# A change to a kernel

A Trainium2 kernel in raw Bass. Each change is traced through the code before it is run; then its result is given, and at the end why.

## The inputs

From the reference program:

~~~python
kernel_name = 'mk_conv_seq_d2_conv_nhwc512_r2_5fb94e'
~~~

The reference program's inputs, by name, type and shape:

~~~text
x: float32 [4, 32, 32, 256]
L0_conv_ln_g: float32 [256]
L0_conv_ln_b: float32 [256]
L0_conv_wq: float32 [256, 256]
L0_conv_bq: float32 [256]
L0_conv_wv: float32 [256, 256]
L0_conv_bv: float32 [256]
L0_conv_dw_w: float32 [256, 1, 7, 7]
L0_conv_dw_b: float32 [256]
L0_conv_pw_w: float32 [2, 256, 1, 1]
L0_conv_mq_w: float32 [256, 256]
L0_conv_mq_b: float32 [256]
L0_conv_mk_w: float32 [256, 256]
L0_conv_mk_b: float32 [256]
L0_conv_mv_w: float32 [256, 256]
L0_conv_mv_b: float32 [256]
L0_conv_mo_w: float32 [256, 256]
L0_conv_mo_b: float32 [256]
L0_conv_mlp_w: float32 [256, 256]
L0_conv_mlp_b: float32 [256]
L1_conv_w_theta: float32 [256, 32]
L1_conv_b_theta: float32 [32]
L1_conv_w_phi: float32 [256, 32]
L1_conv_b_phi: float32 [32]
L1_conv_w_g: float32 [256, 128]
L1_conv_b_g: float32 [128]
L1_conv_w_o: float32 [128, 256]
L1_conv_b_o: float32 [256]
L1_conv_sigma: float32 []
~~~

## The kernel

This version passes the check below. Parts that the changes do not touch are left out, as marked.

~~~python
from contextlib import ExitStack
import numpy as np
import concourse.bass as bass
from concourse import mybir
F32 = mybir.dt.float32
F32R = mybir.dt.float32r
I32 = mybir.dt.int32
ALU = mybir.AluOpType
ACT = mybir.ActivationFunctionType
AX = mybir.AxisListType
P = 128
B, H, W, C = 4, 32, 32, 256
HW = H * W
NT = HW // P
CB = C // P
R, KS = 2, 7
HG_, WG_ = H // R, W // R
S_ = HG_ * WG_
# ... lines 19 to 22 left out
NJ = HW // C
# ... lines 24 to 28 left out
UNITS = NHG * NJ
STEPS = UNITS + 3
NEWTON = 3
RSQRT_STEPS = 3 + 3 * NEWTON
# ... lines 33 to 40 left out
K_M32 = K_YP + NT
K_N = K_M32 + 32
def shape_constants():
    k = np.zeros((P, K_N), np.float32)
    p = np.arange(P)
    k[:, K_ID:K_ID + P] = np.eye(P)
    ref_x = (np.arange(WG_, dtype=np.float32) + np.float32(0.5)) * np.float32(2.0 / WG_) - np.float32(1.0)
    ref_y = (np.arange(HG_, dtype=np.float32) + np.float32(0.5)) * np.float32(2.0 / HG_) - np.float32(1.0)
    k[:, K_REF:K_REF + S_] = np.repeat(ref_x, HG_)[None]
    k[:, K_REF + S_:K_REF + 2 * S_] = np.tile(ref_y, WG_)[None]
    k[:, K_XP] = -(p % W)
    for t in range(NT):
        k[:, K_YP + t] = -((P // W) * t + p // W)
# ... lines 54 to 67 stand in the diff
        self.uses = {key: n for n, key in enumerate(uses)}
        assert len(self.uses) == len(uses)
    def full(self, b, key):
        return b * len(self.uses) + (self.uses[key] + 2)
    def empty(self, b, key):
        return b * len(self.uses) + (self.uses[key] + 1)
    def done(self, b, key):
        return b * len(self.uses) + (self.uses[key] + 2)
class Use:
    def __init__(self, tile, filled, drained, before):
        self.tile, self.filled, self.drained = tile, filled, drained
        self.empty = before + 1
        self.full = before + 2
        self.done = before + 2
class Ring:
    def __init__(self, tiles, filled, drained, first, body, last, held=None):
        self.filled, self.drained = filled, drained
        self.tiles = tiles
        self.bank, holds, k = {}, {}, 0
        for key, _ in body:
            holds = {bank: until for bank, until in holds.items() if until != key}
            while k in holds:
                k = (k + 1) % len(tiles)
            self.bank[key] = k
            if key in (held or {}):
                holds[k] = held[key]
            k = (k + 1) % len(tiles)
        self.segments = {"first": first, "body": body, "last": last}
        self.delta = dict(body)
    def count(self, segment, k, until=None):
        order = self.segments[segment]
        return sum(self.bank[key] == k for key, _ in (order if until is None else order[:order.index(until)]))
    def turns_before(self, turn, k):
        if isinstance(turn, int) and turn == 0:
            return 0
        return (turn - 1) * self.count("body", k) + self.count("first", k)
    def make(self, k, before):
        return Use(self.tiles[k], self.filled[k], self.drained[k], before)
    def use(self, key, image):
        k = self.bank[key]
        turn, delta = image - self.delta[key], self.delta[key]
        if isinstance(image, int):
# ... lines 110 to 113 left out
            segment = "first" if turn == 0 else "last" if turn == B - 1 else "body"
# ... lines 115 to 117 left out
    def previous(self, key, image):
        k = self.bank[key]
        if isinstance(image, int):
            return self.make(k, -1) if image == 0 else self.use(key, image - 1)
        entry = (key, self.delta[key])
        after = min(self.count(segment, k) - self.count(segment, k, entry) for segment in ("first", "body")
                    if entry in self.segments[segment])
        return self.make(k, self.turns_before(image - self.delta[key], k) - after)
def build(nc, a, out):
    x_rows = a["x"].rearrange("b h w c -> b (h w) c")
    out_rows = out.rearrange("b h w c -> b (h w) c")
    ctx = ExitStack()
    with ctx:
        def sb(name, shape, dt=F32):
            return ctx.enter_context(nc.sbuf_tensor(name, shape, dt))
        def sem(name):
            return ctx.enter_context(nc.semaphore(name))
# ... lines 135 to 137 left out
        wq = sb("wq", [P, CB, C])
        w_qh = sb("w_qh", [P, CB, C])
        w_kh = sb("w_kh", [P, CB, C])
        w_vh = sb("w_vh", [P, CB, C])
        mo = sb("mo", [P, CB, C])
        mlp = sb("mlp", [P, CB, C])
        w_tp = sb("w_tp", [P, CB, 2 * C8])
        w_g = sb("w_g", [P, CB, C2])
# ... lines 146 to 161 left out
        pw_all = sb("pw_all", [P, CB, 2, P])
        conv_w = sb("conv_w", [P, 8, 2, KS, 32])
        ones = sb("ones", [P, 32])
        xa = sb("xa", [P, NT, C])
        xln = sb("xln", [P, NT, C])
        hat = xln
        qpad = sb("qpad", [P, CB, 2, PLANE, PADW])
        cstack = sb("cstack", [P, 4, CROWS, PADW])
        gel = sb("gel", [P, CB, S_])
        pos = sb("pos", [P, 2, S_])
        hat_x = sb("hat_x", [P, S_])
        samp = sb("samp", [P, CB, C])
# ... lines 174 to 179 left out
        st1 = sb("st1", [P, NT, 6])
        mv1 = sb("mv1", [P, NT, 2])
        rs1 = sb("rs1", [P, 4, NT])
        k_st = sb("k_st", [P, HQ, NHG, S_], F32R)
        q_st = sb("q_st", [P, NH, HW], F32R)
        vh = sb("vh", [P, 2, C])
# ... lines 186 to 193 left out
        xb = sb("xb", [P, 2, NJ, C])
        z = sb("z", [P, 2, NJ, C])
        zn = sb("zn", [P, 2, NJ, C])
        mid = zn
        st2 = sb("st2", [P, NT, 6])
        mv2 = sb("mv2", [P, NT, 2])
        rs2 = sb("rs2", [P, 4, NT])
        zt = sb("zt", [P, CB, HW])
# ... lines 202 to 206 left out
        rd1 = sb("rd1", [P, NT])
# ... lines 208 to 218 left out
        mvb_all = zt[:, 1, 0:C]
        vec_rows = zt[0:N_ROWS, 1, C:C + 3 * P].rearrange("p (n c) -> p n c", n=3)
        dw_g = zt[:, 1, 640:640 + 16 * KS].rearrange("p (k h x) -> p k h x", k=8, h=2)
        ps_s = ctx.enter_context(nc.psum_tensor("ps_s", [P, 4, S_], F32))
        ps_t = ctx.enter_context(nc.psum_tensor("ps_t", [P, 4, S_], F32))
        ps_v = ctx.enter_context(nc.psum_tensor("ps_v", [P, 2, S_], F32))
        ps_d = [ctx.enter_context(nc.psum_tensor(f"ps_d{k}", [P, 2, S_], F32)) for k in range(3)]
        two = range(2)
# ... lines 227 to 233 stand in the diff
                    5: [("g", lh) for lh in two], 6: [("gt",)], 7: [("mxt1", lh) for lh in two],
                    10: [("ag", lh) for lh in two] + [("den",)] + [("o", cb, jp) for cb in two for jp in two]}
        def keyed(keys, delta):
            return [(key, delta) for key in keys]
        def in_turn(l1, front):
            order = keyed(l1_order[-1] if l1 else [], -1)
            for s in range(STEPS):
                order += keyed([("mxt", s - 1)] if 1 <= s <= UNITS else [], 0)
                if l1 and s == 3:
                    order += keyed(l1_order[s], -1)
                if front:
                    for cb in range(CB):
                        order += keyed(qimg[cb] if s == QIMG_AT[cb] else [], 1)
                        order += keyed([conv[cb]] if s == CONV_AT[cb] else [], 1)
                    order += keyed([("qh", *QUERY_AT[s])] if s in QUERY_AT else [], 1)
                    order += keyed(qh[1] + [("off",)] if s == STEPS - 1 else [], 1)
                if l1 and s != 3:
                    order += keyed(l1_order.get(s, []), -1)
            order += keyed([("z", cb, jp) for cb in two for jp in two], 0)
            order += keyed([("samp",)] if front else [], 1)
            order += keyed([("znt", 0, k) for k in range(CB)], 0)
            order += keyed([("kh",), ("vh",)] if front else [], 1)
# ... lines 256 to 258 left out
        s_units = {s: [("s", s, cb) for cb in two] for s in range(UNITS)}
        t_units = {s: [("t", s - 2, pr) for pr in two] for s in range(2, UNITS + 2)}
        s_l1 = {5 + lh: [("s1", lh)] for lh in two}
        t_l1 = {8 + lh: [("t1", lh)] for lh in two}
        l1_last = keyed([key for s in sorted(l1_order) for key in l1_order[s]], 0)
        ring = Ring(ps_d, [sem(f"dense{k}_filled") for k in range(3)], [sem(f"dense{k}_drained") for k in range(3)],
                    keyed(front_order, 0) + in_turn(False, True), in_turn(True, True), in_turn(True, False) + l1_last,
                    held={("conv", 0): ("qh", 0, 0), ("conv", 1): ("qh", 1, 0)})
        use = ring.use
        s_ring, t_ring = [
            Ring([ps], [sem(f"{name}_filled")], [sem(f"{name}_drained")], score_order(units, {}),
                 score_order(units, l1), score_order(units, l1) + keyed([key for n in sorted(l1) for key in l1[n]], 0))
# ... lines 271 to 278 stand in the diff
        setup_dve = sem("setup_copies")
        setup_pool = sem("setup_fills")
# ... lines 281 to 291 stand in the diff
        conv_in = [signal(f"conv_in{cb}", 4, 16) for cb in range(CB)]
        conv_done = signal("conv_gelu", CB)
        pos_step = signal("pos_step", 3)
        hat_dist = signal("hat_dist", 1 + NT)
        hat_relu = signal("hat_relu", 2)
        hat_done = signal("hat_done", 1)
        k_hi_done = signal("k_hi_done", 1)
        k_in = signal("k_in", 3, 16, credit=True)
        q_hi_done = signal("q_hi_done", NHG * 2)
        q_in = [signal(f"q_in{hg}", 3, 16, credit=True) for hg in range(NHG)]
        max_hi = signal("max_hi", UNITS)
        max_split = signal("max_split", UNITS, credit=True)
        max_in = [signal(f"max_in{k}", UNITS // 2, 16, credit=True) for k in range(2)]
# ... lines 305 to 308 left out
        ln2_stat = signal("ln2_stat", NT, credit=True)
        ln2_aggr = signal("ln2_aggr", NT)
        rsqrt2 = signal("rsqrt2", RSQRT_STEPS, credit=True)
        zn_done = signal("zn_done", NT)
        gelu_done = signal("mlp_gelu", 4)
        y_done = signal("y_done", 2, credit=True)
# ... lines 315 to 320 left out
        max1_split = signal("max1_split", 2, credit=True)
        max1_in = [signal(f"max1_in{k}", 1, 16, credit=True) for k in range(2)]
        rd1_step = signal("rd1_step", 2)
        out_stored = signal("out_stored", 1, 16, credit=True)
        class Loads:
            def __init__(self, name):
                self.sem, self.pairs = sem(name), []
# ... lines 328 to 333 left out
            def start(self, sp):
                for dst, src in self.pairs:
                    sp.dma_start(dst, src).then_inc(self.sem, 16)
            def wait(self, eng):
                eng.wait_ge(self.sem, 16 * len(self.pairs))
        for_q, for_norm, for_conv, for_fused, for_rest = [
            Loads(f"loaded_for_{name}") for name in ("q", "norm", "conv", "fused", "rest")]
        for_q.add(consts[:], a["shape_constants"])
        for_q.add_matrix(wq[:], a["L0_conv_wq"])
# ... lines 343 to 346 left out
        for at, name in ((0, "bq"), (2, "bv"), (4, "mq_b"), (6, "mk_b"), (8, "ln_g"), (10, "ln_b"), (12, "dw_b")):
            for_conv.add(vec_rows[at:at + 2, 0, :], a["L0_conv_" + name].rearrange("(t p) -> t p", p=P))
        for_conv.add(vec_rows[14:18, 0, :], a["L0_conv_pw_w"].rearrange("o (t p) h w -> (o t) (h w p)", p=P))
        for at, name in ((18, "b_theta"), (19, "b_phi")):
            for_conv.add(vec_rows[at:at + 1, 0, 0:C8], a["L1_conv_" + name].rearrange("(a p) -> a p", a=1))
        for_conv.add(vec_rows[20:21, 0, :], a["L1_conv_b_g"].rearrange("(a p) -> a p", a=1))
        dw = a["L0_conv_dw_w"].rearrange("(b c k) o h w -> c b k (o h) w", b=CB, k=4)
        for dy in range(KS):
            hi, g = divmod(dy, 4)
            for cb in range(CB):
# ... lines 357 to 362 left out
        for_rest.add_matrix(mo[:], a["L0_conv_mo_w"])
        for_rest.add_to_all_rows(mob_all[:], a["L0_conv_mo_b"])
        for_rest.add_matrix(mlp[:], a["L0_conv_mlp_w"])
        for_rest.add_to_all_rows(mlpb_all[:], a["L0_conv_mlp_b"])
        for_rest.add_matrix(w_tp[:, :, 0:C8], a["L1_conv_w_theta"])
        for_rest.add_matrix(w_tp[:, :, C8:2 * C8], a["L1_conv_w_phi"])
        for_rest.add_matrix(w_g[:], a["L1_conv_w_g"])
        for_rest.add(w_o[:], a["L1_conv_w_o"])
        for_rest.add_to_all_rows(bo_all[:], a["L1_conv_b_o"])
        for_rest.add(sigma[:], a["L1_conv_sigma"].rearrange("(a c) -> a c", a=1).broadcast_to([P, 1]))
        gates = {n: sem(f"gate_{n}") for n in ("sp", "dve", "pool")}
        def gate(eng, name):
            eng.sem_inc(gates[name], 1)
        def conv_tile(b, cb):
            if isinstance(b, int) and b == 0 and cb:
# ... lines 378 to 384 left out
        def _(sp):
# ... lines 386 to 393 left out
            def load_a(b):
                sp.wait_ge(xln_ready.sem, xln_ready.before(b, 2))
                gate(sp, "sp")
                k = ring.previous(("samp",), b)
                sp.wait_ge(k.drained, k.done)
                gate(sp, "sp")
                sp.dma_start(xa[:], x_rows[b].rearrange("(t p) c -> p t c", p=P)).then_inc(xa_in.sem, 16)
            def load_b(b):
# ... lines 402 to 407 left out
                sp.dma_start(xb[:], x_rows[b].rearrange("(k p j) c -> p k j c", k=2, j=NJ)).then_inc(xb_in.sem, 16)
            def stack_conv(b, cb):
                for jp in range(2):
                    k = use(("qimg", cb, jp), b)
                    sp.wait_ge(k.drained, k.done)
                    gate(sp, "sp")
                if isinstance(b, int) and b == 0:
                    pass
                elif cb:
                    k = use(("conv", 0), b)
# ... lines 418 to 427 left out
            def stack_q(b, hg):
                for jp in range(2):
                    k = use(("qh", hg, jp), b)
                    sp.wait_ge(k.drained, k.done)
                    gate(sp, "sp")
                if not (isinstance(b, int) and b == 0):
                    k = t_ring.use(("t", hg * NJ + NJ - 1, 1), b - 1)
# ... lines 435 to 440 left out
            def stack_k(b):
                k = use(("kh",), b)
# ... lines 443 to 447 left out
            def max_row(b, u):
                hg, j = divmod(u, NJ)
# ... lines 450 to 461 left out
            def store(b):
# ... lines 463 to 467 left out
                sp.dma_start(out_rows[b].rearrange("(k p j) c -> p k j c", k=2, j=NJ), z[:]).then_inc(out_stored.sem, 16)
            def turn(pb, b, nb):
                if nb is not None:
                    load_a(nb)
                stack_k(b)
                load_b(b)
                for s in range(STEPS):
                    if 1 <= s <= UNITS:
                        max_row(b, s - 1)
                    if nb is not None and s == CONV_AT[0] - 1:
                        stack_conv(nb, 0)
                    if nb is not None and s == CONV_AT[1] - 1:
                        stack_conv(nb, 1)
                    if pb is not None and s == 7:
                        max_rows1(pb)
                    if nb is not None and s == 8:
                        stack_q(nb, 0)
                if nb is not None:
# ... lines 486 to 500 stand in the diff
            with sp.Fori(1, B - 1) as b:
                turn(b - 1, b, b + 1)
            turn(B - 2, B - 1, None)
            max_rows1(B - 1)
            store(B - 1)
            sp.wait_ge(out_stored.sem, out_stored.at(B - 1, 1))
        @block.tensor
        def _(pe):
            def turn_weights(w, ps):
                for nt in range(2):
                    for kt in range(2):
                        ins = pe.transpose(ps[:, nt, kt * P:(kt + 1) * P], w[:, kt, nt * P:(nt + 1) * P], ident)
                ins.then_inc(setup_pe, 1)
            def multiply_weights(wt, m, ps):
                for kt in range(2):
                    for nt in range(2):
                        ins = pe.matmul(ps[:, kt, :], wt[:, nt, kt * P:(kt + 1) * P], m[:, nt, :],
# ... lines 518 to 525 stand in the diff
                                       ident[0:N_ROWS, 0:N_ROWS])
                ins.then_inc(setup_pe, 1)
            def setup_queries():
                for_fused.wait(pe)
                turn_weights(t_wv, ps_s[:, 2:4, :])
                pe.wait_ge(setup_dve, D_MKP)
                multiply_weights(t_wqt, t_mqp, ps_t[:, 0:2, :])
                for n, (m, bc) in enumerate(((t_mqp, bq_c), (t_mkp, bv_c))):
# ... lines 534 to 538 left out
            def setup_values():
                pe.wait_ge(setup_dve, D_WVT)
                multiply_weights(t_wvt, t_mkp, ps_t[:, 2:4, :])
                multiply_weights(t_wvt, t_mv, ps_s[:, 0:2, :])
                pe.wait_ge(setup_pool, 6)
                for nt in range(2):
                    ins = pe.matmul(ps_s[:, 2, :], t_bv[:, nt, :], t_mv[:, nt, :], start=nt == 0, stop=nt == 1)
                ins.then_inc(setup_pe, 1)
            def open_bank(key, b):
                k = use(key, b)
                pe.wait_ge(k.drained, k.empty)
                return k.tile
            def close_bank(key, b, ins):
                ins.then_inc(use(key, b).filled, 1)
            def read_by(key, b):
                k = use(key, b)
# ... lines 555 to 562 stand in the diff
                        ins = pe.matmul(ps[:, jj, :], xln[:, t, cb * P:(cb + 1) * P], wq[:, kt, :],
                                        start=kt == 0, stop=kt == 1)
                close_bank(("qimg", cb, jp), b, ins)
            def conv_part(b, cb, hi, shifts):
                if hi == 0 and 0 in shifts:
                    open_bank(("conv", cb), b)
                    pe.wait_ge(conv_in[cb].sem, conv_in[cb].at(b, 4))
                ps = use(("conv", cb), b).tile
# ... lines 571 to 576 left out
                if hi == 1 and KS - 1 in shifts:
                    close_bank(("conv", cb), b, ins)
            def offsets(b):
                ps = open_bank(("off",), b)
                pe.wait_ge(conv_done.sem, conv_done.at(b, CB))
                for o in range(2):
                    for kt in range(CB):
                        ins = pe.matmul(ps[:, o, :], pw_all[:, kt, o, :], gel[:, kt, :], start=kt == 0, stop=kt == 1)
                close_bank(("off",), b, ins)
            def queries(b, hg, jp):
                ps = open_bank(("qh", hg, jp), b)
# ... lines 588 to 591 left out
                close_bank(("qh", hg, jp), b, ins)
            def sample(b):
                ps = open_bank(("samp",), b)
                pe.wait_ge(hat_done.sem, hat_done.at(b, 1))
                for st in range(2):
                    for t in range(NT):
                        ins = pe.matmul(ps[:, st, :], hat[:, t, st * P:(st + 1) * P], xa[:, t, :],
                                        start=t == 0, stop=t == NT - 1)
                close_bank(("samp",), b, ins)
            def keys(b):
                ps = open_bank(("kh",), b)
                read_by(("samp",), b)
                for hg in range(NHG):
                    for st in range(2):
                        ins = pe.matmul(ps[:, hg, :], w_kh[:, st, hg * P:(hg + 1) * P], samp[:, st, :],
                                        start=st == 0, stop=st == 1)
                close_bank(("kh",), b, ins)
            def value_rows(b):
                ps = open_bank(("vh",), b)
                for rb in range(2):
                    for st in range(2):
                        ins = pe.matmul(ps[:, rb, :], samp[:, st, rb * P:(rb + 1) * P], w_vh[:, st, :],
                                        start=st == 0, stop=st == 1)
                close_bank(("vh",), b, ins)
            def scores(b, u, cb):
                hg, j = divmod(u, NJ)
# ... lines 618 to 623 left out
                for h in range(HQ):
                    ins = pe.matmul(ps_s[:, h, :], q_st[0:96, hg * HQ + h, j * S_ + cb * P:j * S_ + (cb + 1) * P],
# ... lines 626 to 634 left out
            def shifted(b, u, pr):
                hg, j = divmod(u, NJ)
# ... lines 637 to 646 left out
            def values(b, u):
                hg = u // NJ
# ... lines 649 to 651 left out
                if u == 0:
                    read_by(("vh",), b)
                for den in range(2):
                    for mt in range(2):
                        for h in range(HQ):
                            hh = hg * HQ + h
                            wt = ones[:] if den else vh[:, mt, hh * HD:(hh + 1) * HD]
# ... lines 659 to 671 left out
            def turn_rows(b, cb):
                for kt in range(CB):
                    ps = open_bank(("znt", cb, kt), b)
                    if kt == 0:
                        pe.wait_ge(zn_done.sem, zn_done.at(b, (cb + 1) * NJ))
                    for j in range(NJ):
# ... lines 678 to 680 left out
            def mlp_rows(b, cb):
                for jp in range(2):
# ... lines 683 to 686 left out
                    for jj in range(2):
                        j = 2 * jp + jj
                        for kt in range(CB):
# ... lines 690 to 692 left out
            def turn_output(b, cb):
                for kt in range(CB):
# ... lines 695 to 697 left out
                    for j in range(NJ):
# ... lines 699 to 701 left out
            def project1(b, name, w, m):
                for lh in range(2):
                    ps = open_bank((name, lh), b)
                    for kt in range(CB):
# ... lines 706 to 716 left out
            def scores1(b, lh):
# ... lines 718 to 724 left out
                for n in range(4):
                    ins = pe.matmul(ps_s[:, n, :], th_st[0:96, lh * 512 + n * P:lh * 512 + (n + 1) * P],
# ... lines 727 to 743 left out
            def attend1(b):
# ... lines 745 to 755 left out
                for mt in range(2):
                    for q in range(4):
                        rows = prob1[:, mt].rearrange("p (cb q r j) -> p q cb j r", cb=2, q=4, j=NJ)[:, q]
# ... lines 759 to 790 left out
            def turn(pb, b, nb):
                front = nb is not None
                if pb is not None:
                    l1_step(pb, -1)
                for s in range(STEPS):
# ... lines 796 to 803 left out
                    if pb is not None and s in (0, 1):
                        l1_step(pb, s)
# ... lines 806 to 809 left out
                    if pb is not None and s == 3:
                        l1_step(pb, s)
                    for cb in range(CB):
                        if front and s == QIMG_AT[cb]:
                            q_image(nb, cb, 0)
                            q_image(nb, cb, 1)
                        if front and s in (CONV_AT[cb], CONV_AT[cb] + 1):
                            conv_part(nb, cb, s - CONV_AT[cb], range(4))
                    if pb is not None and s in (5, 6):
                        scores1(pb, s - 5)
                    if pb is not None and s in (8, 9):
                        shifted1(pb, s - 8)
                    for cb in range(CB):
                        if front and s in (CONV_AT[cb], CONV_AT[cb] + 1):
                            conv_part(nb, cb, s - CONV_AT[cb], range(4, KS))
                    if front and s in QUERY_AT:
                        queries(nb, *QUERY_AT[s])
                    if front and s == STEPS - 1:
# ... lines 828 to 830 left out
                    if pb is not None and s not in (0, 1, 3):
                        l1_step(pb, s)
                project(b, 0)
                project(b, 1)
                if front:
                    sample(nb)
                turn_rows(b, 0)
# ... lines 838 to 847 stand in the diff
                conv_part(0, cb, 0, range(KS))
                conv_part(0, cb, 1, range(KS))
            pe.wait_ge(setup_dve, D_QUERY)
            queries(0, 0, 0)
            queries(0, 0, 1)
            pe.wait_ge(setup_pool, 7)
            offsets(0)
# ... lines 855 to 861 left out
            for_rest.wait(pe)
# ... lines 863 to 874 left out
                if s != 5:
                    l1_step(B - 1, s)
        def await_bank(eng, key, b):
            k = use(key, b)
            eng.wait_ge(k.filled, k.full)
            return k.tile
        def drain(ins, key, b):
# ... lines 882 to 892 stand in the diff
                k = use(("conv", cb), b)
                act.wait_ge(k.drained, k.done)
                act.activation(gel[:, cb, :], gel[:, cb, :], ACT.Gelu).then_inc(conv_done.sem, 1)
            def offset_tanh(b):
                ps = await_bank(act, ("off",), b)
                drain(act.activation(pos[:].rearrange("p a s -> p (a s)"), ps[:].rearrange("p a s -> p (a s)"),
                                     ACT.Tanh), ("off",), b)
            def query_hi(b, hg, jp):
                if hg == 0 and jp == 0:
                    act.wait_ge(k_in.sem, k_in.before(b, 3))
                if hg == 1 and jp == 0:
                    k = use(("conv", 1), b)
                    act.wait_ge(k.filled, k.full)
                ps = await_bank(act, ("qh", hg, jp), b)
                act.activation(q_parts[hg][0][:, jp * 512:(jp + 1) * 512], ps[:].rearrange("p a s -> p (a s)"),
                               ACT.Identity, bias=bqh_c[:, hg:hg + 1]).then_inc(q_hi_done.sem, 1)
            def hats(b):
                act.wait_ge(pos_step.sem, pos_step.at(b, 3))
                act.activation(hat_x[:], pos[:, 1, :], ACT.Abs, bias=consts[:, K_XP:K_XP + 1]).then_inc(hat_dist.sem, 1)
                k = use(("qh", 1, 1), b)
                act.wait_ge(k.filled, k.full)
                for t in range(NT):
                    act.activation(hat[:, t, :], pos[:, 0, :], ACT.Abs,
                                   bias=consts[:, K_YP + t:K_YP + t + 1]).then_inc(hat_dist.sem, 1)
                act.wait_ge(hat_dist.sem, hat_dist.at(b, 1))
                act.activation(hat_x[:], hat_x[:], ACT.Relu, bias=1.0, scale=-1.0).then_inc(hat_relu.sem, 1)
                act.wait_ge(hat_dist.sem, hat_dist.at(b, 1 + NT))
                act.activation(hat[:], hat[:], ACT.Relu, bias=1.0, scale=-1.0).then_inc(hat_relu.sem, 1)
            def sampled(b):
                ps = await_bank(act, ("samp",), b)
                drain(act.activation(samp[:], ps[:], ACT.Copy), ("samp",), b)
            def key_hi(b):
                act.wait_ge(q_in[0].sem, q_in[0].at(b, 3))
                ps = await_bank(act, ("kh",), b)
# ... lines 927 to 944 left out
            def norm_turned(b, cb):
                for kt in range(CB):
# ... lines 947 to 956 left out
            def output_turned(b, cb):
                for kt in range(CB):
                    ps = await_bank(act, ("yt", cb, kt), b)
                    drain(act.activation(
                        zt[:, kt, cb * 512:(cb + 1) * 512].rearrange("p (q j) -> p j q", j=NJ),
# ... lines 962 to 1005 left out
            def turn(pb, b, nb):
                front = nb is not None
                if pb is not None:
                    l1_step(pb, -1)
                for s in range(STEPS):
# ... lines 1011 to 1013 left out
                        exps(b, s - 2)
                    if front and s in QUERY_AT:
                        query_hi(nb, *QUERY_AT[s])
                    if front and s == STEPS - 1:
                        conv_gelu(nb, 0)
                        conv_gelu(nb, 1)
                        query_hi(nb, 1, 0)
# ... lines 1021 to 1027 stand in the diff
                    hats(nb)
                    sampled(nb)
# ... lines 1030 to 1036 stand in the diff
            query_hi(0, 0, 0)
            query_hi(0, 0, 1)
            offset_tanh(0)
            query_hi(0, 1, 0)
            query_hi(0, 1, 1)
            for_q.wait(act)
            hats(0)
            sampled(0)
# ... lines 1045 to 1052 left out
        def _(dve):
# ... lines 1054 to 1057 left out
            def setup_orders():
                for_conv.wait(dve)
                setup_copy(vec_rows[:, 1, :].rearrange("r (d h) -> r d h", h=HQ),
                           vec_rows[:, 0, :].rearrange("r (h d) -> r d h", h=HQ))
                setup_copy(vec_rows[:, 2, :].rearrange("r (k c) -> r k c", k=4),
                           vec_rows[:, 0, :].rearrange("r (c k) -> r k c", k=4))
                dve.wait_ge(setup_pe, 1)
                setup_copy(t_wqt, ps_s[:, 0:2, :])
# ... lines 1066 to 1068 left out
            def setup_queries():
                for_fused.wait(dve)
# ... lines 1071 to 1074 left out
                setup_copy(t_wvt, ps_s[:, 2:4, :])
# ... lines 1076 to 1080 left out
            def setup_values():
# ... lines 1082 to 1084 left out
                setup_copy(w_vh[:], ps_s[:, 0:2, :])
                dve.wait_ge(setup_pe, 8)
                dve.tensor_tensor(bvh_all[:], ps_s[:, 2, :], mvb_all[:], ALU.add).then_inc(setup_dve, 1)
            def rsqrt(sig, b, first, var, w):
                y, t, v = w[:, 1], w[:, 2], w[:, 3]
                n = [first]
                def step(ins):
                    ins.then_inc(sig.sem, 1)
                    n[0] += 1
                    dve.wait_ge(sig.sem, sig.at(b, n[0]))
                step(dve.tensor_scalar(v, var, EPS, None, ALU.add))
                step(dve.tensor_scalar(t.bitcast(I32), v.bitcast(I32), 1, None, ALU.logical_shift_right))
                step(dve.tensor_scalar(y.bitcast(I32), t.bitcast(I32), -1.0, float(0x5F3759DF), ALU.mult, ALU.add))
                for _ in range(NEWTON):
# ... lines 1099 to 1118 stand in the diff
                dve.tensor_tensor(part, part, over_rows(lng_all, NJ), ALU.mult).then_inc(ln1_scaled.sem, 1)
# ... lines 1120 to 1126 stand in the diff
                        gate(dve, "dve")
                ps = await_bank(dve, ("qimg", cb, jp), b)
                drain(dve.tensor_tensor(
                    qpad[:, cb, :, 8 * jp + 2:8 * jp + 10, KS // 2:KS // 2 + W],
                    ps[:].rearrange("p a (r q x) -> p q (a r) x", q=2, x=W),
                    bq_all[:].rearrange("p a (r q x) -> p q (a r) x", q=2, x=W), ALU.add), ("qimg", cb, jp), b)
            def query_lo(b, hg, jp):
                ps = await_bank(dve, ("qh", hg, jp), b)
                hi, lo = [part[:, jp * 512:(jp + 1) * 512] for part in q_parts[hg]]
                dve.wait_ge(q_hi_done.sem, q_hi_done.at(b, 2 * hg + jp + 1))
                drain(dve.scalar_tensor_tensor(lo, ps[:].rearrange("p a s -> p (a s)"), bqh_c[:, hg:hg + 1],
                                               hi.bitcast(F32), ALU.add, ALU.subtract), ("qh", hg, jp), b)
            def conv_out(b, cb):
                ps = await_bank(dve, ("conv", cb), b)
                drain(dve.tensor_scalar(gel[:, cb, :], ps[:, 0, :], dwb_c[:, cb:cb + 1], None, ALU.add), ("conv", cb), b)
            def positions(b):
                k = use(("off",), b)
# ... lines 1144 to 1147 left out
                dve.tensor_scalar(flat, flat, 1.0, float(H // R) / 2.0, ALU.add, ALU.mult).then_inc(pos_step.sem, 1)
                dve.wait_ge(pos_step.sem, pos_step.at(b, 2))
                dve.tensor_scalar(flat, flat, 1.0, 0.5 * (W - 1), ALU.add, ALU.mult).then_inc(pos_step.sem, 1)
            def hats(b):
                dve.wait_ge(hat_relu.sem, hat_relu.at(b, 2))
                dve.tensor_tensor(hat[:], hat[:], hat_x[:].rearrange("p (a s) -> p a s", a=1).broadcast_to([P, NT, S_]),
                                  ALU.mult).then_inc(hat_done.sem, 1)
            def key_lo(b):
                ps = await_bank(dve, ("kh",), b)
# ... lines 1157 to 1160 left out
                drain(ins, ("kh",), b)
            def value_rows(b):
                ps = await_bank(dve, ("vh",), b)
                drain(dve.tensor_tensor(vh[:], ps[:], over_rows(bvh_all, 2), ALU.add), ("vh",), b)
            def maxima(b, u, cb):
# ... lines 1166 to 1171 left out
                dve.tensor_reduce(mx[:, cb, :], ps_s[:], AX.X, ALU.max).then_inc(k.drained, 1)
# ... lines 1173 to 1190 left out
            def normalise(b, u):
                hg, j = divmod(u, NJ)
# ... lines 1193 to 1195 left out
                dve.tensor_tensor(att[:, hg, j * S_:(j + 1) * S_], ps_v[:, 0, :], rden[:],
                                  ALU.mult).then_inc(v_bank.drained, 1)
            def residual(b, blocks):
# ... lines 1199 to 1207 left out
                for cb in blocks:
                    for jp in range(2):
                        k = use(("z", cb, jp), b)
                        dve.wait_ge(k.drained, k.done)
                        for jj in range(2):
                            n = cb * NJ + 2 * jp + jj
                            dve.bn_stats(st2[:, n, :], z[:, cb, 2 * jp + jj, :]).then_inc(ln2_stat.sem, 1)
            def residual_norm(b, blocks):
                first, last = blocks[0] * NJ, (blocks[-1] + 1) * NJ
                dve.wait_ge(ln2_stat.sem, ln2_stat.at(b, last))
                gate(dve, "dve")
                for n in range(first, last):
                    dve.bn_aggr(mv2[:, n, :], st2[:, n, :]).then_inc(ln2_aggr.sem, 1)
                dve.wait_ge(ln2_aggr.sem, ln2_aggr.at(b, last))
                rsqrt(rsqrt2, b, RSQRT_STEPS * (blocks[0] > 0), mv2[:, first:last, 1], rs2[:, :, first:last])
                dve.wait_ge(y_done.sem, y_done.before(b, 2))
                for n in range(first, last):
                    cb, j = divmod(n, NJ)
                    dve.tensor_scalar(zn[:, cb, j, :], z[:, cb, j, :], mv2[:, n, 0:1], rs2[:, 1, n:n + 1],
                                      ALU.subtract, ALU.mult).then_inc(zn_done.sem, 1)
# ... lines 1228 to 1266 left out
            def maxima1(b, lh):
# ... lines 1268 to 1270 left out
                dve.tensor_reduce(mx1[:, lh, :], ps_s[:], AX.X, ALU.max).then_inc(k.drained, 1)
# ... lines 1272 to 1278 left out
            def result(b):
                ps = await_bank(dve, ("den",), b)
                beside = b if isinstance(b, int) and b == B - 1 else b + 1
# ... lines 1282 to 1287 left out
                dve.tensor_scalar(rd1[:], rd1[:], sigma[:], None, ALU.mult).then_inc(rd1_step.sem, 1)
                dve.wait_ge(rd1_step.sem, rd1_step.at(b, 2))
                for cb in range(2):
                    dve.wait_ge(ybo_done.sem, ybo_done.at(b, cb + 1))
                    for jp in range(2):
                        ps = await_bank(dve, ("o", cb, jp), b)
                        for jj in range(2):
                            j = 2 * jp + jj
                            n = cb * NJ + j
                            ins = dve.scalar_tensor_tensor(z[:, cb, j, :], ps[:, jj, :], rd1[:, n:n + 1],
                                                           z[:, cb, j, :], ALU.mult, ALU.add)
# ... lines 1299 to 1305 left out
                    theta_phi(b)
                if s in (5, 6):
                    maxima1(b, s - 5)
                if s == 5:
                    g_rows(b)
                if s == 10:
                    result(b)
# ... lines 1313 to 1319 stand in the diff
                    if s < UNITS:
                        maxima(b, s, 0)
                    if s >= 3:
                        denominators(b, s - 3)
                    if pb is not None and s == 1:
                        l1_step(pb, s)
                    if s < UNITS:
                        maxima(b, s, 1)
                        split_maxima(b, s)
# ... lines 1329 to 1335 stand in the diff
                        if s in (1, 2):
                            row_norm(nb, s - 1)
                        for cb in range(CB):
                            if s == QIMG_AT[cb]:
                                q_image(nb, cb, 0)
                                q_image(nb, cb, 1)
                            if s == CONV_AT[cb] + 1:
                                conv_out(nb, cb)
                        if s in QUERY_AT:
                            query_lo(nb, *QUERY_AT[s])
                        if s == STEPS - 1:
                            query_lo(nb, 1, 0)
                            query_lo(nb, 1, 1)
# ... lines 1349 to 1380 stand in the diff
            conv_out(0, 1)
            query_lo(0, 0, 0)
            query_lo(0, 0, 1)
            positions(0)
            query_lo(0, 1, 0)
            query_lo(0, 1, 1)
            setup_values()
            dve.wait_ge(setup_dve, D_ALL)
            hats(0)
            key_lo(0)
            value_rows(0)
            for_rest.wait(dve)
# ... lines 1393 to 1399 left out
        def _(pool):
# ... lines 1401 to 1404 left out
            for_conv.wait(pool)
            for_q.wait(pool)
            pool.tensor_tensor(
# ... lines 1408 to 1410 left out
                ALU.mult).then_inc(setup_pool, 1)
            pool.wait_ge(setup_dve, D_COLS)
            pool.tensor_copy(t_bv, bv_c.rearrange("p (t a) -> p t a", a=1).broadcast_to([P, 2, P])).then_inc(setup_pool, 1)
            pool.tensor_copy(pw_all[:].rearrange("p t o c -> p o t c"),
                             pw_c.rearrange("p (o t a) -> p o t a", o=2, a=1).broadcast_to([P, 2, CB, P])
                             ).then_inc(setup_pool, 1)
            for_rest.wait(pool)
            pool.tensor_scalar(bo_all[:], bo_all[:], sigma[:], None, ALU.mult).then_inc(setup_pool, 1)
# ... lines 1419 to 1425 left out
            def outputs(b):
# ... lines 1427 to 1429 left out
                for cb in range(2):
                    for kt in range(CB):
# ... lines 1432 to 1434 left out
                    pool.tensor_tensor(z[:, cb], z[:, cb], over_rows(bo_all, NJ), ALU.add).then_inc(ybo_done.sem, 1)
            def turn(pb, b):
                if pb is not None:
                    outputs(pb)
                for u in range(UNITS):
                    spread(b, u)
                    if u in (3, 5):
# ... lines 1442 to 1444 left out
                        pool.tensor_tensor(half, half, over_rows(mob_all, NJ), ALU.add).then_inc(xb_biased.sem, 1)
# ... lines 1446 to 1472 left out
~~~

## The check

Each version is built for the chip and then run in the instruction-level simulator with its race detector on. The run must end, and the outputs must be finite and agree with the reference within bounds. A version can fail by a data race, a semaphore race, a deadlock, NaN or inf, wrong values, a read of memory that it has not written, or a refusal by the build. The simulator fills memory that was never written with NaN and refuses most reads of bytes that still belong to an earlier tile.

## Change 1, to the kernel above

~~~diff
--- before.py
+++ after.py
@@ -54,14 +54,15 @@
     k[:, K_M32:K_M32 + 32] = (p[:, None] % 32 == np.arange(32)[None])
     return k
 class Signal:
-    def __init__(self, sem, per, unit=1, credit=False):
-        self.sem, self.per, self.unit = sem, per, unit
+    def __init__(self, sem, per, unit=1, credit=False, more=0):
+        self.sem, self.per, self.unit, self.more = sem, per, unit, more * unit
         self.start = per * unit if credit else 0
     def at(self, b, n):
-        return b * (self.per * self.unit) + (self.start + n * self.unit)
+        more = 0 if isinstance(b, int) and b == 0 else self.more
+        return b * (self.per * self.unit) + (self.start + more + n * self.unit)
     def before(self, b, n):
         assert self.start and n >= 1
-        return b * (self.per * self.unit) + (self.start + (n - self.per) * self.unit)
+        return self.at(b, n - self.per)
 class Bank:
     def __init__(self, filled, drained, uses):
         self.filled, self.drained = filled, drained
@@ -227,7 +228,7 @@
         qimg = [[("qimg", cb, jp) for jp in two] for cb in range(CB)]
         qh = [[("qh", hg, jp) for jp in two] for hg in range(NHG)]
         conv = [("conv", cb) for cb in range(CB)]
-        front_order = qimg[0] + qimg[1] + conv + qh[0] + [("off",)] + qh[1] + [("samp",), ("kh",), ("vh",)]
+        front_order = [qimg[cb][jp] for jp in two for cb in range(CB)] + conv + qh[0] + [("off",)] + qh[1] + [("samp",), ("kh",), ("vh",)]
         l1_order = {-1: [("mlp", 0, jp) for jp in two],
                     0: [("znt", 1, k) for k in range(CB)], 1: [("mlp", 1, jp) for jp in two],
                     2: [("yt", cb, k) for cb in two for k in range(CB)], 3: [("tp", lh) for lh in two],
@@ -271,8 +272,8 @@
             for ps, name, units, l1 in ((ps_s, "scores", s_units, s_l1), (ps_t, "shifted", t_units, t_l1))]
         v_bank = Bank(sem("values_filled"), sem("values_drained"), list(range(UNITS)))
         signals = []
-        def signal(name, per, unit=1, credit=False):
-            s = Signal(sem(name), per, unit, credit)
+        def signal(name, per, unit=1, credit=False, more=0):
+            s = Signal(sem(name), per, unit, credit, more)
             signals.append(s)
             return s
         setup_pe = sem("setup_products")
@@ -281,11 +282,12 @@
         minus_rows = sem("minus_rows")
         D_ORDERS, D_WQT, D_COLS, D_MKP, D_WVT, D_QUERY, D_ALL = 2, 3, 4, 6, 7, 10, 13
         xa_in = signal("xa_in", 1, 16)
+        xa_first_in = sem("xa_first_half_in")
         xb_in = signal("xb_in", 1, 16)
         xb_biased = signal("xb_biased", 2)
         ln1_stat = signal("ln1_stat", NT, credit=True)
         ln1_aggr = signal("ln1_aggr", NT)
-        rsqrt1 = signal("rsqrt1", RSQRT_STEPS + 1, credit=True)
+        rsqrt1 = signal("rsqrt1", RSQRT_STEPS + 1, credit=True, more=RSQRT_STEPS + 1)
         ln1_norm = signal("ln1_norm", NT)
         ln1_scaled = signal("ln1_scaled", 2)
         xln_ready = signal("xln_ready", 2, credit=True)
@@ -486,15 +488,17 @@
                     stack_q(nb, 1)
                 if pb is not None:
                     store(pb)
+            halves = x_rows[0].rearrange("(t p) c -> p t c", p=P)
+            sp.dma_start(xa[:, 0:NJ, :], halves[:, 0:NJ, :]).then_inc(xa_first_in, 16)
             for_q.start(sp)
-            load_a(0)
+            sp.dma_start(xa[:, NJ:NT, :], halves[:, NJ:NT, :]).then_inc(xa_in.sem, 16)
             for_norm.start(sp)
             sp.wait_ge(setup_pool, 2)
             for_conv.start(sp)
             for_fused.start(sp)
-            for_rest.start(sp)
             stack_conv(0, 0)
             stack_conv(0, 1)
+            for_rest.start(sp)
             stack_q(0, 0)
             stack_q(0, 1)
             turn(None, 0, 1)
@@ -518,8 +522,6 @@
                                         start=nt == 0, stop=nt == 1)
                 ins.then_inc(setup_pe, 1)
             def setup_vectors():
-                for_q.wait(pe)
-                turn_weights(wq, ps_s[:, 0:2, :])
                 pe.wait_ge(setup_dve, D_ORDERS)
                 for n in range(3):
                     ins = pe.transpose(ps_v[:, 0, 32 * n:32 * n + N_ROWS], vec_rows[:, n, :],
@@ -555,8 +557,7 @@
                 pe.wait_ge(k.drained, k.done)
             def q_image(b, cb, jp):
                 ps = open_bank(("qimg", cb, jp), b)
-                if cb == 0:
-                    pe.wait_ge(xln_ready.sem, xln_ready.at(b, jp + 1))
+                pe.wait_ge(xln_ready.sem, xln_ready.at(b, jp + 1))
                 for jj in range(2):
                     for kt in range(2):
                         t = 4 * jp + 2 * jj + kt
@@ -838,10 +839,12 @@
                 if front:
                     keys(nb)
                     value_rows(nb)
+            for_q.wait(pe)
+            turn_weights(wq, ps_s[:, 0:2, :])
+            for jp in range(2):
+                for cb in range(CB):
+                    q_image(0, cb, jp)
             setup_vectors()
-            for cb in range(CB):
-                q_image(0, cb, 0)
-                q_image(0, cb, 1)
             setup_queries()
             pe.wait_ge(setup_pool, 5)
             for cb in range(CB):
@@ -882,11 +885,11 @@
             ins.then_inc(use(key, b).drained, 1)
         @block.scalar
         def _(act):
-            def row_norm(b):
-                act.wait_ge(rsqrt1.sem, rsqrt1.at(b, RSQRT_STEPS + 1))
+            def row_norm(b, tiles, steps):
+                act.wait_ge(rsqrt1.sem, rsqrt1.at(b, steps))
                 k = ring.previous(("samp",), b)
                 act.wait_ge(k.drained, k.done)
-                for t in range(NT):
+                for t in tiles:
                     act.activation(xln[:, t, :], xa[:, t, :], ACT.Identity, bias=rs1[:, 0, t:t + 1],
                                    scale=rs1[:, 1, t:t + 1]).then_inc(ln1_norm.sem, 1)
             def conv_gelu(b, cb):
@@ -1021,7 +1024,7 @@
                         query_hi(nb, 1, 1)
                         offset_tanh(nb)
                     if front and s == 1:
-                        row_norm(nb)
+                        row_norm(nb, range(NT), RSQRT_STEPS + 1)
                     if pb is not None:
                         l1_step(pb, s)
                 if front:
@@ -1030,7 +1033,8 @@
                 norm_turned(b, 0)
                 if front:
                     key_hi(nb)
-            row_norm(0)
+            row_norm(0, range(NJ), RSQRT_STEPS + 1)
+            row_norm(0, range(NJ, NT), 2 * (RSQRT_STEPS + 1))
             conv_gelu(0, 0)
             conv_gelu(0, 1)
             act.wait_ge(setup_dve, D_QUERY)
@@ -1099,20 +1103,20 @@
                     step(dve.tensor_tensor(t, y, y, ALU.mult))
                     step(dve.scalar_tensor_tensor(t, t, -0.5, v, ALU.mult, ALU.mult))
                     step(dve.scalar_tensor_tensor(y, t, 1.5, y, ALU.add, ALU.mult))
-            def row_stats(b):
-                dve.wait_ge(xa_in.sem, xa_in.at(b, 1))
+            def row_stats(b, tiles):
                 dve.wait_ge(xln_ready.sem, xln_ready.before(b, 2))
-                for t in range(NT):
+                for t in tiles:
                     dve.bn_stats(st1[:, t, :], xa[:, t, :]).then_inc(ln1_stat.sem, 1)
-            def row_deviation(b):
-                dve.wait_ge(ln1_stat.sem, ln1_stat.at(b, NT))
+            def row_deviation(b, tiles, steps):
+                first, last = tiles[0], tiles[-1] + 1
+                dve.wait_ge(ln1_stat.sem, ln1_stat.at(b, last))
                 gate(dve, "dve")
-                for t in range(NT):
+                for t in tiles:
                     dve.bn_aggr(mv1[:, t, :], st1[:, t, :]).then_inc(ln1_aggr.sem, 1)
-                dve.wait_ge(ln1_aggr.sem, ln1_aggr.at(b, NT))
-                rsqrt(rsqrt1, b, 0, mv1[:, :, 1], rs1)
-                dve.scalar_tensor_tensor(rs1[:, 0], mv1[:, :, 0], -1.0, rs1[:, 1], ALU.mult,
-                                         ALU.mult).then_inc(rsqrt1.sem, 1)
+                dve.wait_ge(ln1_aggr.sem, ln1_aggr.at(b, last))
+                rsqrt(rsqrt1, b, steps, mv1[:, first:last, 1], rs1[:, :, first:last])
+                dve.scalar_tensor_tensor(rs1[:, 0, first:last], mv1[:, first:last, 0], -1.0, rs1[:, 1, first:last],
+                                         ALU.mult, ALU.mult).then_inc(rsqrt1.sem, 1)
             def row_norm(b, half):
                 part = xln[:, half * NJ:(half + 1) * NJ, :]
                 dve.wait_ge(ln1_norm.sem, ln1_norm.at(b, (half + 1) * NJ))
@@ -1120,7 +1124,7 @@
                 dve.wait_ge(ln1_scaled.sem, ln1_scaled.at(b, half + 1))
                 dve.tensor_tensor(part, part, over_rows(lnb_all, NJ), ALU.add).then_inc(xln_ready.sem, 1)
             def q_image(b, cb, jp):
-                if jp == 0:
+                if jp == 0 and not (isinstance(b, int) and b == 0):
                     for c in range(CB):
                         k = ring.previous(("conv", c), b)
                         dve.wait_ge(k.filled, k.full)
@@ -1313,7 +1317,8 @@
             def turn(pb, b, nb):
                 front = nb is not None
                 if front:
-                    row_stats(nb)
+                    dve.wait_ge(xa_in.sem, xa_in.at(nb, 1))
+                    row_stats(nb, range(NT))
                 if pb is not None:
                     l1_step(pb, -1)
                 for s in range(STEPS):
@@ -1329,7 +1334,7 @@
                     if s >= 3:
                         normalise(b, s - 3)
                     if front and s == 0:
-                        row_deviation(nb)
+                        row_deviation(nb, range(NT), 0)
                     if pb is not None and s in (3, 6):
                         l1_step(pb, s)
                     if front:
@@ -1349,32 +1354,33 @@
                             positions(nb)
                     if pb is not None and s not in (1, 3, 6):
                         l1_step(pb, s)
-                if pb is not None and front:
+                if front:
                     hats(nb)
-                if front:
                     residual(b, (0, 1))
                     residual_norm(b, (0, 1))
                 else:
                     for cb in range(2):
                         residual(b, (cb,))
                         residual_norm(b, (cb,))
-                if pb is None:
-                    hats(nb)
                 if front:
                     key_lo(nb)
                     value_rows(nb)
-            row_stats(0)
-            row_deviation(0)
+            dve.wait_ge(xa_first_in, 16)
+            row_stats(0, range(NJ))
+            row_deviation(0, range(NJ), 0)
+            dve.wait_ge(xa_in.sem, xa_in.at(0, 1))
+            row_stats(0, range(NJ, NT))
             for_norm.wait(dve)
             row_norm(0, 0)
-            row_norm(0, 1)
-            setup_orders()
+            row_deviation(0, range(NJ, NT), RSQRT_STEPS + 1)
             dve.wait_ge(setup_pool, 3)
             q_image(0, 0, 0)
+            q_image(0, 1, 0)
+            row_norm(0, 1)
             q_image(0, 0, 1)
+            q_image(0, 1, 1)
+            setup_orders()
             setup_columns()
-            q_image(0, 1, 0)
-            q_image(0, 1, 1)
             setup_queries()
             dve.wait_ge(setup_dve, D_QUERY)
             conv_out(0, 0)
~~~

### Trace

1. The hunks in order.
- `Signal`: new `more`, added in `at` except for integer image 0; `before` becomes `at(b, n - per)`.
- `front_order`: the image-0 `qimg` keys go jp-outer, cb-inner (ring `ps_d`).
- `signal`: passes `more`. New semaphore `xa_first_in`; `rsqrt1` gets `more=13`.
- SP: `xa` of image 0 loads in two halves, without `load_a(0)`; `for_rest.start` moves behind both `stack_conv(0, ·)`.
- PE: the `wq` turn leaves `setup_vectors`, and the four `q_image(0, ...)` precede that function. Every `q_image` now waits on `xln_ready`.
- ACT: `row_norm` takes tiles and a step count, and runs twice for image 0.
- DVE: `row_stats` and `row_deviation` take tiles; `q_image` skips its conv wait for image 0; `hats(nb)` precedes the residual in turn 0 too; the setup order changes.

2. Does `rsqrt1` still count right? `RSQRT_STEPS` = 3 + 9 = 12, so per is 13, start 13, more 13. For image 0, `at(0, n)` = 13 + n. The first half makes 12 steps and one `scalar_tensor_tensor`, reaching 26, which is ACT's `at(0, 13)`. The second half enters `rsqrt` with `first` = 13, and its first step waits for `at(0, 14)` = 27, then up to 38, and the last increment gives 39 = `at(0, 26)`, ACT's second wait. Image 1: `at(1, n)` = 13 + 13 + 13 + n = 39 + n, which continues exactly. Image 3 starts at 39 + 26 = 65, equal to 13 credit + 26 + 13 + 13. A symbolic image here is `nb = b + 1` with b from 1, so at least 2; skipping the integer-0 case is right.

3. Does `before` change for the others? With more 0, `at(b, n - per)` is `b*per*unit + start + (n - per)*unit`, the old expression. The assertion remains.

4. Other counts of the split. `NJ` = 1024 // 256 = 4 and `NT` = 8. `ln1_stat` has credit 8: four `bn_stats` give 12 = `at(0, 4)`, four more give 16 = `at(0, 8)`. `ln1_aggr` reaches 4, then 8. `ln1_norm` reaches 4 after ACT's first call; `row_norm(0, 0)` on DVE waits for 4, `row_norm(0, 1)` for 8. Middle and last images call with `range(NT)`: first 0, last 8, the old shapes.

5. Can ACT's wait for 26 be met by a later increment? Increments 27 and up come from the second `row_deviation`, issued after `row_norm(0, 0)`, which waits on `ln1_norm` at 4, and ACT raises that only after seeing 26. The 13th increment is therefore fixed before the 14th is issued.

6. Is `xa` read before it lands? DVE waits `xa_first_in` ≥ 16 before tiles 0–3 and `xa_in.at(0, 1)` = 16 before tiles 4–7. Each semaphore has a single DMA in flight, and the Trainium skill's page on DMA says the full 16 means all data landed. ACT reads each half only after `rsqrt1` values that depend on those stats. `load_a(0)` lost its `xln_ready.before(0, 2)` = 2 and samp waits; both stand for image -1, which has no accesses. The next DMA into `xa` is `load_a(1)`, which waits `xln_ready` ≥ 4 and the samp drain of image 0.

7. Column slices: `rs1[:, :, 0:4]` and `rs1[:, :, 4:8]` are disjoint, so ACT reading the first while DVE writes the second is no overlap. The final `scalar_tensor_tensor` reads `rs1[:, 1, first:last]`, whose last write `step` has waited for. Operands are fp32 in SBUF with dim 0 whole.

8. Ring order. PE opens (0,0), (1,0), (0,1), (1,1) as (cb, jp); DVE drains in that order; `front_order` lists the same order. `count` walks that list, and `bank` still comes from the body, so each key keeps its bank and only its place in the first segment moves. Segment totals are unchanged, so later turns see the same offsets. An image-0 entry has delta 0, and the turn's entries have 1, so `index` does not confuse them. The exact lookup for image 0 sits in left-out lines 110 to 117.

9. Deadlock at the start? PE: `for_q`, `wq` turn, jp 0 matmuls need `xln_ready` 3; DVE gives that in `row_norm(0, 0)`. DVE then drains (0,0,0) and (0,1,0), and only afterwards makes `xln_ready` 4, for which PE waits at jp 1. A reused bank needs the drain of an earlier one of the four, and that does not depend on the later ones. Then PE's `setup_vectors` waits `setup_dve` 2, from `setup_orders` behind the q images on DVE; that needs `for_conv`, which needs only `setup_pool` 2. `setup_pe` is 1 after the `wq` turn and 2 after the vectors, as before. No cycle.

10. `for_rest` later: visible users are Pool after `pw_all` (`setup_pool` 7), PE after `offsets(0)`, and DVE after `value_rows(0)`. `stack_conv(0, ·)` waits on `qimg` drains, which need `for_q`, `for_norm` and fills. Neither side needs `for_rest`; it starts.

11. PSUM during the moved code: the `wq` turn fills `ps_s[:, 0:2]`, 2 KiB, one bank. DVE copies it after `setup_pe` ≥ 1. In between PE writes the `ps_d` tiles and `ps_v`; `setup_queries` writes `ps_s[:, 2:4]`, the other bank; `ps_s[:, 0:2]` is written again only after `D_WVT`, which follows that copy on `setup_dve`.

12. `q_image(0, ...)` on DVE now precedes `for_conv.wait(dve)`, formerly met in `setup_orders`. It reads `bq_all` and writes `qpad`. The fill of `qpad` is behind `setup_pool` ≥ 3, which is kept. `lng_all` and `lnb_all` follow `for_norm.wait(dve)` as before. Which load group carries `bq_all` is in left-out lines 343 to 346. If it is `for_norm`, DVE waited; if `for_q`, PE's wait reaches DVE through `filled`. Only `for_conv` would open a gap, and the printed `for_conv` lines load vectors, not `bq_all`. It stays a residual risk.

13. `stack_conv(0, 1)` can now run before `setup_columns`, since its `qimg` drains moved ahead. Does its target hold live setup data? `conv_tile` chooses a separate tile for image 0, cb 1, on left-out lines 378 to 384. The setup data seen in `zt` (`vec_rows`, `dw_g`) lies in plane 1; `cstack` itself is a separate allocation. The alternative tile cannot be told from print.

14. Skipped conv wait for image 0: it concerned conv of image -1, which never reads `qpad`. Closed.

15. `hats(nb)` earlier in turn 0. DVE waits `hat_relu`, from ACT's `hats(1)`, which needs `pos_step` (DVE, inside the steps) and `qh` (1,1) filled by PE before `project`. PE may stall at the fourth `z` bank until DVE's residual, but nothing before `hats` needs that. In the last turn neither form calls it. PE's `sample(1)` follows the projections, as in middle turns. No cycle.

16. Weighing. Counts, ring order, bank use and waits agree. The riskiest new access is DVE's `q_image(0, 0, 0)` ahead of `for_conv.wait(dve)`; `for_norm.wait(dve)` and `dve.wait_ge(setup_pool, 3)` close what is printed. The unseen target of `stack_conv(0, 1)` comes next; a fault in either would be a data race. The forecast is a pass.

Verdict before the run: it passes the check (chance of passing: 77 in 100).

### Result

The version passed the check.

## Why change 1 passed

A near version failed with a semaphore race:

~~~text
SemaphoreRace: DVE (I-3480) waits for semaphore $116 xa_in >= 16, which can be met by SP (I-80) (incremented it to 16) and also by SP (I-83) (incremented it to 32): on hardware the wait may pass after either.
~~~

From that version to this one:

~~~diff
--- before.py
+++ after.py
@@ -282,5 +282,6 @@
         minus_rows = sem("minus_rows")
         D_ORDERS, D_WQT, D_COLS, D_MKP, D_WVT, D_QUERY, D_ALL = 2, 3, 4, 6, 7, 10, 13
-        xa_in = signal("xa_in", 1, 16, more=1)
+        xa_in = signal("xa_in", 1, 16)
+        xa_first_in = sem("xa_first_half_in")
         xb_in = signal("xb_in", 1, 16)
         xb_biased = signal("xb_biased", 2)
@@ -489,5 +490,5 @@
                     store(pb)
             halves = x_rows[0].rearrange("(t p) c -> p t c", p=P)
-            sp.dma_start(xa[:, 0:NJ, :], halves[:, 0:NJ, :]).then_inc(xa_in.sem, 16)
+            sp.dma_start(xa[:, 0:NJ, :], halves[:, 0:NJ, :]).then_inc(xa_first_in, 16)
             for_q.start(sp)
             sp.dma_start(xa[:, NJ:NT, :], halves[:, NJ:NT, :]).then_inc(xa_in.sem, 16)
@@ -1103,6 +1104,5 @@
                     step(dve.scalar_tensor_tensor(t, t, -0.5, v, ALU.mult, ALU.mult))
                     step(dve.scalar_tensor_tensor(y, t, 1.5, y, ALU.add, ALU.mult))
-            def row_stats(b, tiles, loads):
-                dve.wait_ge(xa_in.sem, xa_in.at(b, loads))
+            def row_stats(b, tiles):
                 dve.wait_ge(xln_ready.sem, xln_ready.before(b, 2))
                 for t in tiles:
@@ -1318,5 +1318,6 @@
                 front = nb is not None
                 if front:
-                    row_stats(nb, range(NT), 1)
+                    dve.wait_ge(xa_in.sem, xa_in.at(nb, 1))
+                    row_stats(nb, range(NT))
                 if pb is not None:
                     l1_step(pb, -1)
@@ -1365,7 +1366,9 @@
                     key_lo(nb)
                     value_rows(nb)
-            row_stats(0, range(NJ), 1)
+            dve.wait_ge(xa_first_in, 16)
+            row_stats(0, range(NJ))
             row_deviation(0, range(NJ), 0)
-            row_stats(0, range(NJ, NT), 2)
+            dve.wait_ge(xa_in.sem, xa_in.at(0, 1))
+            row_stats(0, range(NJ, NT))
             for_norm.wait(dve)
             row_norm(0, 0)
~~~

The place most likely to break is the split load of `xa` for image 0: two DMAs are now started by SP where one stood. In this version the first half raises its own semaphore, `.then_inc(xa_first_in, 16)`, and the second raises `xa_in`. `dve.wait_ge(xa_first_in, 16)` and `dve.wait_ge(xa_in.sem, xa_in.at(0, 1))`, which is 16, therefore each have one possible source. The next increment of `xa_in` is `load_a(1)`, held by `xln_ready` at 4, which DVE reaches only after its wait for `xa_in` at 16.

The near version raised `xa_in` from both halves, with `more=1`. Its message names that: DVE's wait for 16 can be met by I-80 (to 16) and also by I-83 (to 32), likely the first and second half. Nothing orders the two completions, so a count of 16 did not identify the first half.

The deciding rule comes from the message. The Trainium skill's DMA page gives the mechanism: when two DMAs in flight share a semaphore, the later one's early engine completions can fill the count, hence one semaphore per in-flight slot.

`rsqrt1` may keep one semaphore because DVE issues increment 27 only after ACT has passed 26.

The trace in hindsight. Step 6 decided it: "Each semaphore has a single DMA in flight", together with `load_a(1)` held by `xln_ready` ≥ 4. Step 5 did the same for `rsqrt1`. Step 16 ranked other accesses as riskier and did not return to the paired loads. 

Steps 8, 12 and 13 reached left-out lines: the exact ring lookup, the load group of `bq_all`, and the tile chosen by `conv_tile`. Steps 11 and 15 also lean on unprinted parts of `setup_queries` and of the turn bodies. The pass settles these doubts for the simulator: no race or deadlock was reported there. It does not reveal which load group carries `bq_all`, and the chip was not run.

To carry over. When one DMA load is split into two that may be in flight together, check that a wait for the first part cannot be met by the second part's increments; here a semaphore for each half settles it.
